# A change to a kernel

A Trainium2 kernel in raw Bass. Each change is traced through the code before it is run; then its result is given, and at the end why.

## The inputs

From the reference program:

~~~python
kernel_name = 'mk_recurrent_d1_jaxref_r8_65c235'
~~~

The reference program's inputs, by name, type and shape:

~~~text
L0_attn_X: float32 [8, 256, 256]
L0_attn_ln_w: float32 [256]
L0_attn_ln_b: float32 [256]
L0_attn_W_in: float32 [256, 768]
L0_attn_b_in: float32 [768]
L0_attn_W_out: float32 [256, 256]
L0_attn_b_out: float32 [256]
L0_ffn_gate_weight: float32 [8, 256]
L0_ffn_gate_up_proj: float32 [8, 1024, 256]
L0_ffn_down_proj: float32 [8, 256, 512]
~~~

## The kernel

This version passes the check below. Parts that the changes do not touch are left out, as marked.

~~~python
from contextlib import ExitStack
import concourse.bass as bass
from concourse import mybir
P = 128
F32 = mybir.dt.float32
F32R = mybir.dt.float32r
I32 = mybir.dt.int32
ALU = mybir.AluOpType
ACT = mybir.ActivationFunctionType
AX_X = mybir.AxisListType.X
B, S, D = 8, 256, 256
NT = B * S // P
TPB = S // P
KD = D // P
E, TOPK = 8, 2
I = 512
KI = I // P
HALF = D // 2
QTR = HALF // 2
JOBS = (TOPK * NT * P + E * (P - 1)) // P
EPS = 1e-5
WARM = 45
XCH = 4
GRP = 2
RW = 3
NA = 4
CREDIT = 16
C_IDENT = 0
C_UPPER = C_IDENT + P
C_COS = C_UPPER + P
C_SIN = C_COS + TPB * QTR
C_REV = C_SIN + TPB * QTR
C_CONT = C_REV + E * NT
C_GRID = C_CONT + E * NT
C_JOB = C_GRID + E * NT
C_ROW = C_JOB + JOBS * E
C_ALL = C_ROW + 3
class Chain:
    def __init__(self, eng, sem):
        self.eng, self.sem, self.start, self.n, self.i, self.per = eng, sem, 0, 0, None, 0
    def enter(self, i, per):
        self.start, self.n, self.i, self.per = self.start + self.n, 0, i, per
    def leave(self, trips):
        assert self.n == self.per, self.n
        self.start, self.n, self.i = self.start + self.per * trips, 0, None
    def link(self, ins):
        ins.then_inc(self.sem, 1)
        self.n += 1
        at = self.start + self.n
        self.eng.wait_ge(self.sem, at if self.i is None else self.i * self.per + at)
def moe_mix_kernel(nc, x, ln_w, ln_b, w_in, b_in, w_out, b_out, w_gate, w_gu, w_dn, consts, out):
    with ExitStack() as ctx:
        def sb(name, shape, dt=F32):
            return ctx.enter_context(nc.sbuf_tensor(name, shape, dt))
        def sem(name):
            return ctx.enter_context(nc.semaphore(name))
        rows_in = nc.dram_tensor("rows_in", [JOBS * P, D], F32, kind="Internal").ap()
        rows_out = nc.dram_tensor("rows_out", [JOBS * P, D], F32, kind="Internal").ap()
        st_gu = sb("st_gu", [P, KD, 2 * I])
        gu_h, gu_l = (sb(n, [P, RW, KD, 2 * I], F32R) for n in ("gu_h", "gu_l"))
        dn_h, dn_l = (sb(n, [P, RW, KI, D], F32R) for n in ("dn_h", "dn_l"))
        win_h, win_l = (sb(n, [P, KD, 3 * D], F32R) for n in ("win_h", "win_l"))
        wout_h, wout_l = (sb(n, [P, KD, D], F32R) for n in ("wout_h", "wout_l"))
        wgate = sb("wgate", [P, KD, E])
        bias = sb("bias", [2, 4 * D], F32R)
        ones2 = sb("ones2", [2, P], F32R)
        lnwb = sb("lnwb", [P, 2, KD])
        lnb2 = sb("lnb2", [P, KD, 2])
        cst = sb("cst", [P, C_ALL])
        ones = sb("ones", [P, P])
        ident = cst[:, C_IDENT:C_IDENT + P]
        upper = cst[:, C_UPPER:C_UPPER + P]
        xs = sb("xs", [P, NT, D])
        xn = sb("xn", [P, NT, D])
        ss = xs
        bns = sb("bns", [P, NT, 6])
        mv = sb("mv", [P, 2, NT, 2])
        eps = sb("eps", [P, 1])
        std = sb("std", [P, 2, NT])
        rstd = sb("rstd", [P, 2, NT])
        ET = E * NT
        xnT = sb("xnT", [P, 2, KD, P])
        pr = sb("pr", [P, ET])
        ex = sb("ex", [P, ET])
        tmp = sb("tmp", [P, ET])
        first = sb("first", [P, ET])
        second = sb("second", [P, ET])
        both = sb("both", [P, ET])
        cum = sb("cum", [P, ET])
        before = sb("before", [P, ET])
        slot = sb("slot", [P, ET])
        rt = sb("rt", [P, 8, NT])
        wts = sb("wts", [P, 2, NT])
        slots_f = sb("slots_f", [P, 2, NT])
        slots_i = sb("slots_i", [P, 2, NT], I32)
        nblk = sb("nblk", [P, E])
        blk_end = sb("blk_end", [P, E])
        blk_beg = sb("blk_beg", [P, E])
        blk_end_i = sb("blk_end_i", [1, E], I32)
# ... lines 100 to 102 left out
        def cutter(tensor, size):
            at = [0]
            def cut(*shape):
                n = 1
                for d in shape:
                    n *= d
                v = tensor[:, at[0]:at[0] + n]
                at[0] += n
                assert at[0] <= size
                names = "abcd"[:len(shape)]
                if len(shape) > 1:
                    v = v.rearrange(f"p ({' '.join(names)}) -> p {' '.join(names)}", **dict(zip(names, shape)))
                return v
            return cut
        work_a = sb("work_a", [P, 4608])
        cut = cutter(work_a, 4608)
        win = cut(KD, 3 * D)
        wout = cut(KD, D)
        brow = cut(4 * D)[0:2, :]
        winf = cut(KD, 3 * D)
        cut = cutter(work_a, 4608)
        h0 = cut(TPB, D)
        qk = cut(2, TPB, 2, D)
        rc = cut(TPB, 2, HALF)
        rs = cut(TPB, 2, HALF)
        kv = cut(TPB, D)
        ksq = cut(2, D)
        cut = cutter(sb("parts_a", [P, 3072], F32R), 3072)
        hT_h, hT_l = (cut(2, TPB, KD, P) for n in range(2))
        yT_h, yT_l = (cut(TPB, KD, P) for n in range(2))
        small = sb("small", [P, 12])
        knorm2, knorm, krec = (small[:, 2 * n:2 * n + 2] for n in range(3))
        amix = small[:, 6:6 + KD]
        work_j = sb("work_j", [P, 4096])
        cut = cutter(work_j, 4096)
        st_dn = cut(KI, D)
        xg = cut(2, D)
        sil = cut(2, I)
        bpart = sil[0:2, :, :].rearrange("p a b -> p (a b)")
        hid = cut(2, I)
        yo = cut(2, D)
        zeros = yo[:, 0, :]
        cut = cutter(sb("parts_j", [P, 3072], F32R), 3072)
        xT_h, xT_l = (cut(2, KD, P) for n in range(2))
        dT_h, dT_l = (cut(2, KI, P) for n in range(2))
        GRING, RING = 8, 4
        cut = cutter(work_j, 4096)
        y1 = cut(GRING, D)
        y2 = cut(GRING, D)
        fo = st_gu[:, 0, :].rearrange("p (u d) -> p u d", u=RING)
        xo = st_gu[:, 1, :].rearrange("p (u d) -> p u d", u=RING)
        bank = [ctx.enter_context(nc.psum_tensor(f"bank{n}", [P, 512], F32)) for n in range(8)]
        s_x = [sem(f"s_x{n}") for n in range(XCH)]; s_cst = sem("s_cst"); s_win = sem("s_win"); s_lnb = sem("s_lnb")
        s_wh = sem("s_wh"); s_wl = sem("s_wl"); s_brow = sem("s_brow"); s_bias = sem("s_bias"); s_wg = sem("s_wg")
        s_stgu = sem("s_stgu"); s_stdn = sem("s_stdn"); s_ready = sem("s_ready"); s_pool = sem("s_pool"); s_zero = sem("s_zero"); s_zfill = sem("s_zfill"); s_scat = sem("s_scat")
        s_xg = [sem(f"s_xg{n}") for n in range(2)]
        s_yst = [sem(f"s_yst{n}") for n in range(2)]
        s_gath = [sem(f"s_gath{n}") for n in range(GRING)]
        s_xo = [sem(f"s_xo{n}") for n in range(RING)]
        s_ost = [sem(f"s_ost{n}") for n in range(RING)]
        s_dve = sem("s_dve"); s_act = sem("s_act")
        s_ones = sem("s_ones"); s_mv = sem("s_mv"); s_std = sem("s_std"); s_ident = sem("s_ident"); s_win_f = sem("s_win_f")
        s_xn = sem("s_xn"); s_bsum = sem("s_bsum"); s_bhi = sem("s_bhi"); s_xTp = sem("s_xTp"); s_xT = sem("s_xT"); s_logit = sem("s_logit")
        s_shift = sem("s_shift"); s_exp = sem("s_exp"); s_pick = sem("s_pick"); s_pos = sem("s_pos")
        s_slots = sem("s_slots"); s_jobs = sem("s_jobs")
        s_h0 = sem("s_h0"); s_hTp = sem("s_hTp"); s_hTh = sem("s_hTh"); s_hTl = sem("s_hTl"); s_qkv = sem("s_qkv")
        s_rot = sem("s_rot"); s_right = sem("s_right"); s_rope = sem("s_rope"); s_kn = sem("s_kn")
        s_kv = sem("s_kv"); s_mix = sem("s_mix"); s_amix = sem("s_amix"); s_qTp = sem("s_qTp")
        s_yTh = sem("s_yTh"); s_yTl = sem("s_yTl"); s_att = sem("s_att"); s_sum = sem("s_sum")
        s_jT = sem("s_jT"); s_jxh = sem("s_jxh"); s_jx = sem("s_jx"); s_gate = sem("s_gate"); s_up = sem("s_up")
        s_sil = sem("s_sil"); s_hid = sem("s_hid"); s_hTq = sem("s_hTq"); s_dTh = sem("s_dTh"); s_dT = sem("s_dT")
        s_down = sem("s_down"); s_yo = sem("s_yo")
        s_f = sem("s_f"); s_g = sem("s_g"); s_o = sem("s_o")
        def wait(eng, s, n):
            eng.wait_ge(s, n + CREDIT)
        def start_at_credit(eng, *sems):
            for s in sems:
                eng.sem_inc(s, CREDIT)
        def bc(ap, n, e=E):
            return ap.rearrange("p (a t) -> p a t", a=1).broadcast_to([P, e, n])
        COMBINED = {b: range((b - NA) * NT // (B - NA), (b - NA + 1) * NT // (B - NA)) for b in range(NA, B)}
        block = ctx.enter_context(nc.Block())
        @block.sync
        def _(sp):
            start_at_credit(sp, *s_xg, *s_yst, *s_xo, *s_ost)
            xch = x.rearrange("(t p) d -> p t d", p=P)
            def load_piece(n):
                tiles = slice(n * NT // XCH, (n + 1) * NT // XCH)
                sp.dma_start(xs[:, tiles, :], xch[:, tiles, :]).then_inc(s_x[n], 16)
            sp.dma_start(ident, consts[:, C_IDENT:C_IDENT + P]).then_inc(s_ident, 16)
            for n in range(XCH):
                load_piece(n)
            sp.dma_start(wgate[:, :, :], w_gate).then_inc(s_wg, 16)
            sp.dma_start(lnwb[:, 0, :], ln_w).then_inc(s_win, 16)
            sp.dma_start(lnwb[:, 1, :], ln_b).then_inc(s_win, 16)
            sp.dma_start(win[:, :, :], w_in).then_inc(s_win, 16)
            sp.dma_start(wout[:, :, :], w_out).then_inc(s_win, 16)
            sp.dma_start(brow[:, 0:3 * D], b_in.broadcast_to([2, 3 * D])).then_inc(s_win, 16)
            sp.dma_start(brow[:, 3 * D:4 * D], b_out.broadcast_to([2, D])).then_inc(s_win, 16)
            sp.dma_start(cst[:, C_UPPER:C_ALL], consts[:, C_UPPER:C_ALL]).then_inc(s_cst, 16)
            sp.wait_ge(s_zero, 1)
            sp.dma_start(rows_in.rearrange("(j p) d -> p j d", p=P),
                         zeros.rearrange("p (a d) -> p a d", a=1).broadcast_to([P, JOBS, D])
                         ).then_inc(s_zfill, 16)
            def load(j, u):
                wait(sp, s_jT, j - 1)
                sp.dma_start(xg[:, u, :], rows_in[bass.ds(j * P, P), :]).then_inc(s_xg[u], 16)
            def store(j, u):
                wait(sp, s_yo, j + 1)
                sp.dma_start(rows_out[bass.ds(j * P, P), :], yo[:, u, :]).then_inc(s_yst[u], 16)
# ... lines 213 to 222 left out
            def load_x(t, u, round_):
                wait(sp, s_ost[u], 16 * round_)
                sp.dma_start(xo[:, u, :], x[bass.ds(t * P, P), :]).then_inc(s_xo[u], 16)
            def store_out(t, u):
                wait(sp, s_o, t + 1)
                sp.dma_start(out[bass.ds(t * P, P), :], xo[:, u, :]).then_inc(s_ost[u], 16)
# ... lines 229 to 241 left out
        def _(pool):
            chain = Chain(pool, s_pool)
            link = chain.link
            pool.memset(eps[:, :], EPS)
            pool.memset(zeros, 0.0).then_inc(s_zero, 1)
            pool.memset(ones2[:, :].bitcast(F32), 1.0)
            pool.memset(ones[:, :], 1.0).then_inc(s_ones, 1)
            pool.wait_ge(s_ones, 1)
            pool.wait_ge(s_x[XCH - 1], 16)
            pool.dma_start(st_gu[:, :, :], w_gu[:, 0, :, :]).then_inc(s_stgu, 16)
            pool.dma_start(st_dn, w_dn[:, 0, :, :]).then_inc(s_stdn, 16)
            pool.wait_ge(s_wh, 1)
            pool.tensor_tensor(win_l[:, :, :], winf, win_h[:, :, :].bitcast(F32), ALU.subtract)
            pool.tensor_tensor(wout_l[:, :, :], wout, wout_h[:, :, :].bitcast(F32), ALU.subtract).then_inc(s_wl, 1)
            def high(out_, in_):
                n = in_.shape[0]
                shape = list(in_.shape)
                one = ones[0:n, 0:1]
                if len(shape) == 3:
                    one = one.rearrange("p (a b) -> p a b", a=1)
                link(pool.tensor_tensor(out_, in_, one.broadcast_to(shape), ALU.mult))
            def split(e):
                w = e % RW
                if e >= RW:
                    pool.wait_ge(s_down, pool.value_load(blk_end_i[0:1, e - RW:e - RW + 1], min_val=0,
                                                         max_val=JOBS) + CREDIT)
                for staged, s_st, hi, lo, src in ((st_gu[:, :, :], s_stgu, gu_h, gu_l, w_gu),
                                                  (st_dn, s_stdn, dn_h, dn_l, w_dn)):
                    pool.wait_ge(s_st, 16 * (e + 1))
                    high(hi[:, w, :, :], staged)
                    ins = pool.tensor_tensor(lo[:, w, :, :], staged, hi[:, w, :, :].bitcast(F32), ALU.subtract)
                    link(ins)
                    if e + 1 < E:
                        pool.dma_start(staged, src[:, e + 1, :, :]).then_inc(s_st, 16)
                pool.sem_inc(s_ready, 1)
            split(0)
            pool.wait_ge(s_slots, 1)
            pool.wait_ge(s_zfill, 16)
            for t in range(NT):
                for c in range(TOPK):
                    pool.indirect_dma_start(
                        rows_in, bass.IndirectOffsetOnAxis(slots_i[:, c, t:t + 1], axis=0),
                        xn[:, t, :], None).then_inc(s_scat, 16)
            pool.wait_ge(s_jobs, 1)
            for e in range(1, E):
                split(e)
            for u in range(2):
                wait(pool, s_yst[u], 16 * ((JOBS + 1 - u) // 2))
            for t in range(NT):
                u = t % GRING
                if t >= GRING:
                    wait(pool, s_f, t - GRING + 1)
                for c, y in enumerate((y1, y2)):
                    pool.indirect_dma_start(
                        y[:, u, :], None,
                        rows_out, bass.IndirectOffsetOnAxis(slots_i[:, c, t:t + 1], axis=0)
                        ).then_inc(s_gath[u], 16)
        @block.scalar
        def _(act):
            start_at_credit(act, s_act, s_xT, s_hTh, s_right, s_kn, s_amix, s_yTh, s_sil, s_jxh, s_dTh, s_yo, s_g)
            def deviations(n, tiles):
                act.wait_ge(s_mv, GRP * n + tiles.start // (NT // GRP) + 1)
                act.activation(std[:, n, tiles], mv[:, n, tiles, 1], ACT.Sqrt, bias=eps[:, 0:1]).then_inc(s_std, 1)
            group = [slice(n * NT // GRP, (n + 1) * NT // GRP) for n in range(GRP)]
            act.wait_ge(s_ones, 1)
            deviations(0, group[0])
            for t in range(NT):
                wait(act, s_xTp, t + 1)
                if t >= 2:
                    wait(act, s_logit, t - 1)
                act.activation(xnT[:, t % 2, :, :], bank[t % 2][:, 0:D], ACT.Copy).then_inc(s_xT, 1)
                if t + 1 < NT and (t + 1) % (NT // GRP) == 0:
                    deviations(0, group[(t + 1) * GRP // NT])
                if t == NT // 2 + 1:
                    act.wait_ge(s_win, 16 * 6)
                    act.activation(lnb2[:, :, :],
                                   lnwb[:, 1, :].rearrange("p (k a) -> p k a", a=1).broadcast_to([P, KD, 2]),
                                   ACT.Copy).then_inc(s_lnb, 1)
            for k in range(KD):
                act.activation(winf[:, k, :], win[:, k, :], ACT.Copy, scale=lnwb[:, 0, k:k + 1])
                act.activation(win_h[:, k, :], win[:, k, :], ACT.Copy, scale=lnwb[:, 0, k:k + 1])
            act.activation(wout_h[:, :, :], wout[:, :, :], ACT.Copy).then_inc(s_wh, 1)
            deviations(1, group[0])
            act.wait_ge(s_bsum, 1)
            act.wait_ge(s_cst, 16)
            act.activation(bias[:, :], brow, ACT.Copy)
            act.activation(bpart, brow, ACT.Copy, scale=cst[0:2, C_ROW + 1:C_ROW + 2]).then_inc(s_bhi, 1)
            act.wait_ge(s_shift, 1)
            act.activation(ex[:, :], tmp[:, :], ACT.Exp).then_inc(s_exp, 1)
            def copy_turned(b, w):
                wait(act, s_hTp, b + 1)
                wait(act, s_qkv, TPB * (b - 1))
                act.activation(hT_h[:, w, :, :, :], bank[0][:, :], ACT.Copy).then_inc(s_hTh, 1)
            def copy_right(b, w, u):
                wait(act, s_qkv, TPB * b + u + 1)
                wait(act, s_qTp, b - 1)
                act.activation(qk[:, w, u, :, HALF:D],
                               bank[1 + u][:, :].rearrange("p (a d) -> p a d", a=2)[:, :, HALF:D],
                               ACT.Copy).then_inc(s_right, 1)
            def mix(b):
                wait(act, s_mix, b + 1)
                act.activation(amix[:, :], bank[4][:, 0:KD], ACT.Copy).then_inc(s_amix, 1)
                wait(act, s_amix, b + 1)
                wait(act, s_qTp, b + 1)
                wait(act, s_att, TPB * b)
                for u in range(TPB):
                    for k in range(KD):
                        ins = act.activation(yT_h[:, u, k, :], bank[5][:, u * D + k * P:u * D + (k + 1) * P],
                                             ACT.Copy, scale=amix[:, k:k + 1])
                ins.then_inc(s_yTh, 1)
            def norms(b, w):
                for u in range(TPB):
                    wait(act, s_rope, TPB * b + u + 1)
                    act.activation(ksq[:, u, :], qk[:, w, u, 1, :], ACT.Square,
                                   accum_out=knorm2[:, u:u + 1]).then_inc(s_act, 1)
                wait(act, s_act, TPB * (b + 1))
                wait(act, s_kv, b)
                act.activation(knorm[:, :], knorm2[:, :], ACT.Sqrt).then_inc(s_kn, 1)
            def step(b, w, ahead=2):
                if ahead >= 1:
                    copy_right(b + 1, 1 - w, 0)
                mix(b)
                if ahead >= 2:
                    copy_turned(b + 2, w)
                if ahead >= 1:
                    copy_right(b + 1, 1 - w, 1)
                    norms(b + 1, 1 - w)
            copy_turned(0, 0)
            copy_turned(1, 1)
            for u in range(TPB):
                copy_right(0, 0, u)
            norms(0, 0)
            deviations(1, group[1])
            with act.Fori(0, NA // 2) as i:
                for w in range(2):
                    step(2 * i + w, w)
            def silu(j, u):
                wait(act, s_gate, j + 1)
                wait(act, s_hid, j - 1)
                act.activation(sil[:, u, :], bank[u][:, :], ACT.Silu).then_inc(s_sil, 1)
            def turned(j, u):
                wait(act, s_jT, j + 1)
                wait(act, s_up, j - 1)
                act.activation(xT_h[:, u, :, :], bank[5][:, 0:D], ACT.Copy).then_inc(s_jxh, 1)
            def hidden(j, u):
                wait(act, s_hTq, j + 1)
                wait(act, s_down, j - 1)
                act.activation(dT_h[:, u, :, :], bank[4][:, :], ACT.Copy).then_inc(s_dTh, 1)
            def result(j, u, round_):
                wait(act, s_down, j + 1)
                wait(act, s_yst[u], 16 * round_)
                act.activation(yo[:, u, :], bank[6][:, 0:D], ACT.Copy).then_inc(s_yo, 1)
            act.wait_ge(s_zfill, 16)
            turned(0, 0)
# ... lines 396 to 417 left out
        def _(pe):
            start_at_credit(pe, s_xTp, s_logit, s_hTp, s_qkv, s_mix, s_qTp, s_att, s_jT, s_gate, s_up,
                            s_hTq, s_down)
            pe.wait_ge(s_ones, 1)
            for n in range(WARM):
                pe.matmul(bank[6][:, 0:P], ones[:, :], ones[:, :], start=True, stop=True)
            pe.wait_ge(s_ident, 16)
            pe.wait_ge(s_wg, 16)
            def turn_x(t, u):
                wait(pe, s_xn, t + 1)
                if t >= 2:
                    wait(pe, s_xT, t - 1)
                for k in range(KD):
                    ins = pe.transpose(bank[u][:, k * P:(k + 1) * P], xn[:, t, k * P:(k + 1) * P], ident)
                ins.then_inc(s_xTp, 1)
            def logits(t, u):
                wait(pe, s_xT, t + 1)
                lg = bank[7][:, 0:ET].rearrange("p (e t) -> p e t", e=E)
                for k in range(KD):
                    ins = pe.matmul(lg[:, :, t], xnT[:, u, k, :], wgate[:, k, :],
                                    start=(k == 0), stop=(k == KD - 1))
                ins.then_inc(s_logit, 1)
# ... lines 440 to 445 left out
            for o, lo, hi in ((bank[2], 0, 2 * D), (bank[3], 2 * D, 3 * D)):
                for k in range(KD):
                    ins = pe.matmul(o[0:2, 0:hi - lo], lnb2[:, k, :], win[:, k, lo:hi],
                                    start=(k == 0), stop=(k == KD - 1))
            ins.then_inc(s_brow, 1)
            def products(o, left, right):
                for k in range(KD):
                    (lh, ll), (rh, rl) = left(k), right(k)
                    for a, c in ((lh, rh), (lh, rl), (ll, rh)):
                        ins = pe.matmul(o, a, c, start=False, stop=(k == KD - 1 and a is ll))
                return ins
            def turn_h(b):
                wait(pe, s_h0, b + 1)
                wait(pe, s_hTl, b)
                for u in range(TPB):
                    for k in range(KD):
                        ins = pe.transpose(bank[0][:, u * D + k * P:u * D + (k + 1) * P],
                                           h0[:, u, k * P:(k + 1) * P], ident)
                ins.then_inc(s_hTp, 1)
            def project(b, w, u):
                t = TPB * b + u
                if u == 0:
                    wait(pe, s_hTl, b + 1)
                    wait(pe, s_rot, TPB * b)
                for o, lo, hi in ((bank[1 + u][:, :], 0, 2 * D), (bank[3 + 3 * u][:, 0:D], 2 * D, 3 * D)):
                    if u == 0 and lo:
                        wait(pe, s_kv, b)
                    pe.matmul(o, ones2[:, :], bias[:, lo:hi], start=True, stop=False)
                    ins = products(o, lambda k: (hT_h[:, w, u, k, :], hT_l[:, w, u, k, :]),
                                   lambda k: (win_h[:, k, lo:hi], win_l[:, k, lo:hi]))
                ins.then_inc(s_qkv, 1)
# ... lines 477 to 490 left out
            def project_out(b):
                wait(pe, s_yTl, b + 1)
                wait(pe, s_sum, TPB * b)
                for u in range(TPB):
                    o = bank[7][:, u * D:(u + 1) * D]
                    pe.matmul(o, ones2[:, :], bias[:, 3 * D:4 * D], start=True, stop=False)
                    products(o, lambda k: (yT_h[:, u, k, :], yT_l[:, u, k, :]),
                             lambda k: (wout_h[:, k, :], wout_l[:, k, :])).then_inc(s_att, 1)
            def step(b, w, ahead=2):
                if ahead >= 1:
                    project(b + 1, 1 - w, 0)
                mix(b, w)
                if ahead >= 2:
                    turn_h(b + 2)
                if ahead >= 1:
                    project(b + 1, 1 - w, 1)
                pe.wait_ge(s_slots, 1)
                project_out(b)
            turn_h(0)
            turn_h(1)
            pe.wait_ge(s_bias, 1)
            pe.wait_ge(s_wl, 1)
            project(0, 0, 0)
            pe.wait_ge(s_pick, 1)
            pe.wait_ge(s_cst, 16)
            pe.matmul(bank[7][:, 0:ET], upper, both[:, :], start=True, stop=False)
            pe.matmul(bank[7][:, 0:ET], ones[:, :], before[:, :], start=False, stop=True)
            pe.matmul(bank[7][:, ET:ET + E], ones[:, :],
                      cum[:, :].rearrange("p (e t) -> p e t", e=E)[:, :, NT - 1],
                      start=True, stop=True).then_inc(s_pos, 1)
            project(0, 0, 1)
            with pe.Fori(0, NA // 2) as i:
                for w in range(2):
                    step(2 * i + w, w)
            wait(pe, s_hTl, NA + 2)
            wait(pe, s_rot, TPB * (NA + 1))
            wait(pe, s_kv, NA + 1)
            wait(pe, s_yTl, NA)
            pe.wait_ge(s_jobs, 1)
            def expert(j):
                return pe.value_load(jobi[0:1, bass.ds(j, 1)], min_val=0, max_val=E - 1)
            def turn(j, u, round_):
                wait(pe, s_xg[u], 16 * (round_ + 1))
                wait(pe, s_jx, j)
                for k in range(KD):
                    ins = pe.transpose(bank[5][:, k * P:(k + 1) * P], xg[:, u, k * P:(k + 1) * P], ident)
                ins.then_inc(s_jT, 1)
# ... lines 538 to 551 left out
            def turn_hidden(j, u):
                wait(pe, s_hid, j + 1)
                wait(pe, s_dT, j)
                for c in range(KI):
                    ins = pe.transpose(bank[4][:, c * P:(c + 1) * P], hid[:, u, c * P:(c + 1) * P], ident)
                ins.then_inc(s_hTq, 1)
            def down(j, u, w):
                wait(pe, s_dTh, j + 1)
                wait(pe, s_yo, j)
                wait(pe, s_dT, j + 1)
                n = 0
                for c in range(KI):
                    hi, lo = (g[:, bass.ds(w, 1), c, :] for g in (dn_h, dn_l))
                    for a, b_ in ((dT_h, hi), (dT_l, hi), (dT_h, lo)):
                        ins = pe.matmul(bank[6][:, 0:D], a[:, u, c, :], b_, start=(n == 0), stop=(n == 3 * KI - 1))
                        n += 1
                ins.then_inc(s_down, 1)
            def ready(e):
                pe.wait_ge(s_ready, e + 1)
                return e % RW
            def job_step(j, u, this, nxt, turned=None):
                at = ready(nxt) if nxt is not None else None
                if nxt is not None:
                    half(j + 1, 1 - u, at, 0)
                turn_hidden(j, u)
                if turned is not None:
                    turn(j + 2, u, turned)
                if nxt is not None:
                    half(j + 1, 1 - u, at, 1)
                after = expert(j + 2) if turned is not None else None
                down(j, u, this % RW)
                return after
# ... lines 584 to 592 left out
            def from_carried():
                return [pe.snap(r, min_val=0, max_val=E - 1) for r in carried]
# ... lines 595 to 601 left out
            for j in range(JOBS - 3, JOBS):
                this, nxt = nxt, job_step(j, j % 2, this, nxt, turned=j // 2 + 1 if j + 2 < JOBS else None)
            wait(pe, s_yo, JOBS)
            for b in range(NA, B):
                step(b, b % 2, ahead=min(2, B - 1 - b))
        @block.vector
        def _(dve):
            chain = Chain(dve, s_dve)
            link = chain.link
            start_at_credit(dve, s_rope, s_xn, s_h0, s_hTl, s_rot, s_kv, s_yTl, s_sum, s_jx, s_hid, s_dT, s_f, s_o)
            def aggregate(n, tiles):
                for t in range(tiles.start, tiles.stop):
                    ins = dve.bn_aggr(mv[:, n, t, :], bns[:, t, :])
                ins.then_inc(s_mv, 1)
            def reciprocals(n, tiles):
                dve.wait_ge(s_std, GRP * n + tiles.start // (NT // GRP) + 1)
                link(dve.reciprocal(rstd[:, n, tiles], std[:, n, tiles]))
            def moments(n, tiles):
                for t in range(tiles.start, tiles.stop):
                    if n == 0 and t % (NT // XCH) == 0:
                        dve.wait_ge(s_x[t * XCH // NT], 16)
                    ins = dve.bn_stats(bns[:, t, :], (xs, xn)[n][:, t, :])
                link(ins)
                aggregate(n, tiles)
            group = [slice(n * NT // GRP, (n + 1) * NT // GRP) for n in range(GRP)]
            for tiles in group:
                moments(0, tiles)
                reciprocals(0, tiles)
                for t in range(tiles.start, tiles.stop):
                    dve.tensor_scalar(xn[:, t, :], xs[:, t, :], mv[:, 0, t, 0:1], rstd[:, 0, t:t + 1],
                                      ALU.subtract, ALU.mult).then_inc(s_xn, 1)
            wait(dve, s_xn, NT)
            moments(1, group[0])
            dve.wait_ge(s_brow, 1)
            dve.wait_ge(s_win, 16 * 6)
            dve.tensor_tensor(brow[:, 0:2 * D], brow[:, 0:2 * D], bank[2][0:2, :], ALU.add)
            dve.tensor_tensor(brow[:, 2 * D:3 * D], brow[:, 2 * D:3 * D], bank[3][0:2, 0:D], ALU.add).then_inc(s_bsum, 1)
            reciprocals(1, group[0])
            def normalise(b):
                wait(dve, s_hTp, b)
                for u in range(TPB):
                    t = TPB * b + u
                    ins = dve.tensor_scalar(h0[:, u:u + 1, :], xn[:, bass.ds(t, 1), :], mv[:, 1, bass.ds(t, 1), 0],
                                            rstd[:, 1, bass.ds(t, 1)], ALU.subtract, ALU.mult)
                ins.then_inc(s_h0, 1)
            def low_turned(b, w):
                wait(dve, s_hTh, b + 1)
                dve.tensor_tensor(hT_l[:, w, :, :, :], bank[0][:, :], hT_h[:, w, :, :, :].bitcast(F32),
                                  ALU.subtract).then_inc(s_hTl, 1)
            def rotate(b, w, u):
                t = TPB * b + u
                wait(dve, s_right, t + 1)
                ab = bank[1 + u][:, :].rearrange("p (a d) -> p a d", a=2)
                for o, c in ((rc, C_COS), (rs, C_SIN)):
                    tab = cst[:, c + u * QTR:c + (u + 1) * QTR].rearrange("p (a b f) -> p a b f", a=1, b=1)
                    ins = dve.tensor_tensor(
                        o[:, u, :, :].rearrange("p a (b f) -> p a b f", b=2),
                        ab[:, :, 0:HALF].rearrange("p a (b f) -> p a b f", b=2),
                        tab.broadcast_to([P, 2, 2, QTR]), ALU.mult)
                ins.then_inc(s_rot, 1)
                wait(dve, s_rot, t + 1)
                dve.tensor_tensor(qk[:, w, u, :, 0:QTR], rc[:, u, :, 0:QTR], rs[:, u, :, QTR:HALF], ALU.subtract)
                dve.tensor_tensor(qk[:, w, u, :, QTR:HALF], rc[:, u, :, QTR:HALF], rs[:, u, :, 0:QTR],
                                  ALU.add).then_inc(s_rope, 1)
            def weigh(b, w):
                wait(dve, s_rope, TPB * (b + 1))
                wait(dve, s_mix, b)
                for u in range(TPB):
                    dve.tensor_tensor(kv[:, u, :], bank[3 + 3 * u][:, 0:D], qk[:, w, u, 1, :], ALU.mult)
                wait(dve, s_kn, b + 1)
                dve.reciprocal(krec[:, :], knorm[:, :]).then_inc(s_kv, 1)
            def low_mixed(b):
                wait(dve, s_yTh, b + 1)
                for u in range(TPB):
                    for k in range(KD):
                        ins = dve.scalar_tensor_tensor(
                            yT_l[:, u, k, :], bank[5][:, u * D + k * P:u * D + (k + 1) * P], amix[:, k:k + 1],
                            yT_h[:, u, k, :].bitcast(F32), ALU.mult, ALU.subtract)
                ins.then_inc(s_yTl, 1)
            def add_input(b):
                wait(dve, s_att, TPB * (b + 1))
                for u in range(TPB):
                    t = TPB * b + u
                    dve.tensor_tensor(ss[:, bass.ds(t, 1), :], bank[7][:, u * D:(u + 1) * D],
                                      xn[:, bass.ds(t, 1), :], ALU.add).then_inc(s_sum, 1)
            def step(b, w, ahead=3):
                if ahead >= 1:
                    rotate(b + 1, 1 - w, 0)
                low_mixed(b)
                if ahead >= 2:
                    low_turned(b + 2, w)
                if ahead >= 3:
                    normalise(b + 3)
                if ahead >= 1:
                    rotate(b + 1, 1 - w, 1)
                    weigh(b + 1, 1 - w)
                add_input(b)
            et = lambda a: a.rearrange("p (e t) -> p e t", e=E)
            te = lambda a: a.rearrange("p (e t) -> p t e", e=E)
            logits = bank[7][:, 0:ET]
            top, total, rtotal, m1, m2, i1, den, rden = (rt[:, n, :] for n in range(8))
            wait(dve, s_logit, NT)
            link(dve.tensor_reduce(top, te(logits), AX_X, ALU.max))
            dve.tensor_tensor(et(tmp[:, :]), et(logits), bc(top, NT), ALU.subtract).then_inc(s_shift, 1)
            dve.wait_ge(s_wh, 1)
            normalise(0)
            dve.wait_ge(s_exp, 1)
            link(dve.tensor_reduce(total, te(ex[:, :]), AX_X, ALU.add))
            link(dve.reciprocal(rtotal, total))
            link(dve.tensor_tensor(et(pr[:, :]), et(ex[:, :]), bc(rtotal, NT), ALU.mult))
            dve.wait_ge(s_bhi, 1)
            dve.scalar_tensor_tensor(bias[:, :], bias[:, :].bitcast(F32), cst[0:2, C_ROW + 2:C_ROW + 3], bpart,
                                     ALU.mult, ALU.add).then_inc(s_bias, 1)
            normalise(1)
            rev = cst[:, C_REV:C_REV + ET]
            dve.wait_ge(s_cst, 16)
            for m, pick in ((m1, first), (m2, second)):
                link(dve.tensor_reduce(m, te(pr[:, :]), AX_X, ALU.max))
                link(dve.tensor_tensor(et(tmp[:, :]), et(pr[:, :]), bc(m, NT), ALU.is_equal))
                link(dve.tensor_tensor(tmp[:, :], tmp[:, :], rev, ALU.mult))
                link(dve.tensor_reduce(i1, te(tmp[:, :]), AX_X, ALU.max))
                link(dve.tensor_tensor(et(pick[:, :]), et(rev), bc(i1, NT), ALU.is_equal))
                if pick is first:
                    link(dve.scalar_tensor_tensor(pr[:, :], first[:, :], -2.0, pr[:, :], ALU.mult, ALU.add))
                    low_turned(0, 0)
                    normalise(2)
            link(dve.tensor_tensor(both[:, :], first[:, :], second[:, :], ALU.add))
            link(dve.tensor_tensor_scan(cum[:, :], cst[:, C_CONT:C_CONT + ET], both[:, :], 0.0, ALU.mult, ALU.add))
            dve.tensor_tensor(before[:, :], cum[:, :], both[:, :], ALU.subtract).then_inc(s_pick, 1)
            link(dve.tensor_tensor(den, m1, m2, ALU.add))
            link(dve.reciprocal(rden, den))
            for c, m in enumerate((m1, m2)):
                link(dve.tensor_tensor(wts[:, c, :], m, rden, ALU.mult))
            low_turned(1, 1)
            dve.wait_ge(s_pos, 1)
            count = bank[7][:, ET:ET + E]
            link(dve.tensor_tensor(et(tmp[:, :]), count.rearrange("p (e a) -> p e a", a=1).broadcast_to([P, E, NT]),
                                   et(cst[:, C_GRID:C_GRID + ET]), ALU.is_gt))
            link(dve.tensor_reduce(nblk[:, :], et(tmp[:, :]), AX_X, ALU.add))
            link(dve.tensor_tensor_scan(blk_end[:, :], ones[:, 0:E], nblk[:, :], 0.0, ALU.mult, ALU.add))
            link(dve.tensor_tensor(blk_beg[:, :], blk_end[:, :], nblk[:, :], ALU.subtract))
            link(dve.tensor_scalar(blk_beg[:, :], blk_beg[:, :], float(P), None, ALU.mult))
            link(dve.tensor_tensor(et(slot[:, :]), et(bank[7][:, 0:ET]),
                                   blk_beg[:, :].rearrange("p (e a) -> p e a", a=1).broadcast_to([P, E, NT]), ALU.add))
            for c, pick in enumerate((first, second)):
                link(dve.tensor_tensor(tmp[:, :], slot[:, :], pick[:, :], ALU.mult))
                link(dve.tensor_reduce(slots_f[:, c, :], te(tmp[:, :]), AX_X, ALU.add))
            dve.tensor_copy(slots_i[:, :, :], slots_f[:, :, :]).then_inc(s_slots, 1)
            dve.wait_ge(s_slots, 1)
            link(dve.tensor_copy(blk_end_i[:, :], blk_end[0:1, :]))
            jt = jobt[:, :].rearrange("p (j e) -> p j e", e=E)
            link(dve.tensor_tensor(jt, cst[0:1, C_JOB:C_JOB + JOBS * E].rearrange("p (j e) -> p j e", e=E),
                                   blk_end[0:1, :].rearrange("p (a e) -> p a e", a=1).broadcast_to([1, JOBS, E]),
                                   ALU.is_ge))
            link(dve.tensor_reduce(jobf[:, :], jt, AX_X, ALU.add))
            dve.tensor_scalar(jobi[:, :], jobf[:, :], float(E - 1), None, ALU.min).then_inc(s_jobs, 1)
            dve.wait_ge(s_wl, 1)
            for u in range(TPB):
                rotate(0, 0, u)
            weigh(0, 0)
            for tiles in group[1:]:
                moments(1, tiles)
                reciprocals(1, tiles)
            with dve.Fori(0, NA // 2) as i:
                for w in range(2):
                    step(2 * i + w, w)
            def turned(j, u):
                wait(dve, s_jxh, j + 1)
                wait(dve, s_up, j - 1)
                dve.tensor_tensor(xT_l[:, u, :, :], bank[5][:, 0:D], xT_h[:, u, :, :].bitcast(F32),
                                  ALU.subtract).then_inc(s_jx, 1)
            def product(j, u):
                wait(dve, s_up, j + 1)
                wait(dve, s_sil, j + 1)
                wait(dve, s_hTq, j - 1)
                dve.tensor_tensor(hid[:, u, :], bank[2 + u][:, :], sil[:, u, :], ALU.mult).then_inc(s_hid, 1)
            def hidden(j, u):
                wait(dve, s_dTh, j + 1)
                wait(dve, s_down, j - 1)
                dve.tensor_tensor(dT_l[:, u, :, :], bank[4][:, :], dT_h[:, u, :, :].bitcast(F32),
                                  ALU.subtract).then_inc(s_dT, 1)
            turned(0, 0)
            turned(1, 1)
# ... lines 785 to 796 left out
            for b in range(NA, B):
                step(b, b % 2, ahead=B - 1 - b)
                for t in COMBINED[b]:
# ... lines 800 to 804 left out
                    dve.scalar_tensor_tensor(fo[:, u, :], y2[:, g, :], wts[:, 1, t:t + 1], fo[:, u, :],
                                             ALU.mult, ALU.add).then_inc(s_f, 1)
                for t in COMBINED[b]:
                    u = t % RING
                    wait(dve, s_g, t + 1)
                    link(dve.tensor_tensor(fo[:, u, :], ss[:, t, :], fo[:, u, :], ALU.mult))
                    wait(dve, s_xo[u], 16 * (t // RING + 1))
                    dve.tensor_tensor(xo[:, u, :], xo[:, u, :], fo[:, u, :], ALU.add).then_inc(s_o, 1)
def _constants():
    import numpy as np
# ... lines 815 to 822 left out
    c[:, C_CONT:C_CONT + E * NT] = np.tile((np.arange(NT) > 0), E)
    c[:, C_GRID:C_GRID + E * NT] = np.tile(P * np.arange(NT), E)
# ... lines 825 to 828 left out
def kernel(**inputs):
# ... lines 830 to 834 left out
    def chunks(w):
        return w.reshape(-1, P, w.shape[-1]).transpose(1, 0, 2)
# ... lines 837 to 852 left out
    for name, v in host.items():
        v = np.ascontiguousarray(v)
        arrays[f"in_{name}"] = v
        args.append(nc.dram_tensor(f"in_{name}", v.shape, mybir.dt.from_np(v.dtype), kind="ExternalInput").ap())
    args.append(nc.dram_tensor("result", (B * S, D), F32, kind="ExternalOutput").ap())
# ... lines 858 to 861 left out
~~~

## The check

Each version is built for the chip and then run in the instruction-level simulator with its race detector on. The run must end, and the outputs must be finite and agree with the reference within bounds. A version can fail by a data race, a semaphore race, a deadlock, NaN or inf, wrong values, a read of memory that it has not written, or a refusal by the build. The simulator fills memory that was never written with NaN and refuses most reads of bytes that still belong to an earlier tile.

## Change 1, to the kernel above

~~~diff
--- before.py
+++ after.py
@@ -19,7 +19,7 @@
 QTR = HALF // 2
 JOBS = (TOPK * NT * P + E * (P - 1)) // P
 EPS = 1e-5
-WARM = 45
+WARM = 34
 XCH = 4
 GRP = 2
 RW = 3
@@ -75,7 +75,10 @@
         ss = xs
         bns = sb("bns", [P, NT, 6])
         mv = sb("mv", [P, 2, NT, 2])
+        sums = sb("sums", [P, 2, NT // 2])
+        dif = sb("dif", [P, NT // 2])
         eps = sb("eps", [P, 1])
+        unused = sb("unused", [P, 1])
         std = sb("std", [P, 2, NT])
         rstd = sb("rstd", [P, 2, NT])
         ET = E * NT
@@ -87,7 +90,7 @@
         second = sb("second", [P, ET])
         both = sb("both", [P, ET])
         cum = sb("cum", [P, ET])
-        before = sb("before", [P, ET])
+        before = ex
         slot = sb("slot", [P, ET])
         rt = sb("rt", [P, 8, NT])
         wts = sb("wts", [P, 2, NT])
@@ -114,6 +117,7 @@
                     v = v.rearrange(f"p ({' '.join(names)}) -> p {' '.join(names)}", **dict(zip(names, shape)))
                 return v
             return cut
+        h0 = sb("h0", [P, TPB, D])
         work_a = sb("work_a", [P, 4608])
         cut = cutter(work_a, 4608)
         win = cut(KD, 3 * D)
@@ -121,7 +125,6 @@
         brow = cut(4 * D)[0:2, :]
         winf = cut(KD, 3 * D)
         cut = cutter(work_a, 4608)
-        h0 = cut(TPB, D)
         qk = cut(2, TPB, 2, D)
         rc = cut(TPB, 2, HALF)
         rs = cut(TPB, 2, HALF)
@@ -161,7 +164,7 @@
         s_xo = [sem(f"s_xo{n}") for n in range(RING)]
         s_ost = [sem(f"s_ost{n}") for n in range(RING)]
         s_dve = sem("s_dve"); s_act = sem("s_act")
-        s_ones = sem("s_ones"); s_mv = sem("s_mv"); s_std = sem("s_std"); s_ident = sem("s_ident"); s_win_f = sem("s_win_f")
+        s_ones = sem("s_ones"); s_mv = sem("s_mv"); s_std = sem("s_std"); s_ident = sem("s_ident"); s_sums = sem("s_sums")
         s_xn = sem("s_xn"); s_bsum = sem("s_bsum"); s_bhi = sem("s_bhi"); s_xTp = sem("s_xTp"); s_xT = sem("s_xT"); s_logit = sem("s_logit")
         s_shift = sem("s_shift"); s_exp = sem("s_exp"); s_pick = sem("s_pick"); s_pos = sem("s_pos")
         s_slots = sem("s_slots"); s_jobs = sem("s_jobs")
@@ -250,9 +253,6 @@
             pool.wait_ge(s_x[XCH - 1], 16)
             pool.dma_start(st_gu[:, :, :], w_gu[:, 0, :, :]).then_inc(s_stgu, 16)
             pool.dma_start(st_dn, w_dn[:, 0, :, :]).then_inc(s_stdn, 16)
-            pool.wait_ge(s_wh, 1)
-            pool.tensor_tensor(win_l[:, :, :], winf, win_h[:, :, :].bitcast(F32), ALU.subtract)
-            pool.tensor_tensor(wout_l[:, :, :], wout, wout_h[:, :, :].bitcast(F32), ALU.subtract).then_inc(s_wl, 1)
             def high(out_, in_):
                 n = in_.shape[0]
                 shape = list(in_.shape)
@@ -275,6 +275,9 @@
                         pool.dma_start(staged, src[:, e + 1, :, :]).then_inc(s_st, 16)
                 pool.sem_inc(s_ready, 1)
             split(0)
+            pool.wait_ge(s_wh, 1)
+            pool.tensor_tensor(win_l[:, :, :], winf, win_h[:, :, :].bitcast(F32), ALU.subtract)
+            pool.tensor_tensor(wout_l[:, :, :], wout, wout_h[:, :, :].bitcast(F32), ALU.subtract).then_inc(s_wl, 1)
             pool.wait_ge(s_slots, 1)
             pool.wait_ge(s_zfill, 16)
             for t in range(NT):
@@ -304,30 +307,31 @@
                 act.activation(std[:, n, tiles], mv[:, n, tiles, 1], ACT.Sqrt, bias=eps[:, 0:1]).then_inc(s_std, 1)
             group = [slice(n * NT // GRP, (n + 1) * NT // GRP) for n in range(GRP)]
             act.wait_ge(s_ones, 1)
+            act.activation(unused[:, :], ones[:, 0:1], ACT.Sqrt)
             deviations(0, group[0])
             for t in range(NT):
                 wait(act, s_xTp, t + 1)
                 if t >= 2:
                     wait(act, s_logit, t - 1)
                 act.activation(xnT[:, t % 2, :, :], bank[t % 2][:, 0:D], ACT.Copy).then_inc(s_xT, 1)
-                if t + 1 < NT and (t + 1) % (NT // GRP) == 0:
-                    deviations(0, group[(t + 1) * GRP // NT])
+                if t == NT // GRP - 3:
+                    deviations(0, group[1])
                 if t == NT // 2 + 1:
                     act.wait_ge(s_win, 16 * 6)
                     act.activation(lnb2[:, :, :],
                                    lnwb[:, 1, :].rearrange("p (k a) -> p k a", a=1).broadcast_to([P, KD, 2]),
                                    ACT.Copy).then_inc(s_lnb, 1)
+            deviations(1, group[0])
+            act.wait_ge(s_shift, 1)
+            act.activation(ex[:, :], tmp[:, :], ACT.Exp).then_inc(s_exp, 1)
             for k in range(KD):
                 act.activation(winf[:, k, :], win[:, k, :], ACT.Copy, scale=lnwb[:, 0, k:k + 1])
                 act.activation(win_h[:, k, :], win[:, k, :], ACT.Copy, scale=lnwb[:, 0, k:k + 1])
             act.activation(wout_h[:, :, :], wout[:, :, :], ACT.Copy).then_inc(s_wh, 1)
-            deviations(1, group[0])
             act.wait_ge(s_bsum, 1)
             act.wait_ge(s_cst, 16)
             act.activation(bias[:, :], brow, ACT.Copy)
             act.activation(bpart, brow, ACT.Copy, scale=cst[0:2, C_ROW + 1:C_ROW + 2]).then_inc(s_bhi, 1)
-            act.wait_ge(s_shift, 1)
-            act.activation(ex[:, :], tmp[:, :], ACT.Exp).then_inc(s_exp, 1)
             def copy_turned(b, w):
                 wait(act, s_hTp, b + 1)
                 wait(act, s_qkv, TPB * (b - 1))
@@ -366,8 +370,19 @@
                 if ahead >= 1:
                     copy_right(b + 1, 1 - w, 1)
                     norms(b + 1, 1 - w)
+            def sum_up(tiles):
+                for t in range(tiles.start, tiles.stop):
+                    for n, f in enumerate((ACT.Copy, ACT.Square)):
+                        if t > group[1].start:
+                            act.wait_ge(s_sums, 2 * (t - group[1].start) + n - 1)
+                        act.activation(xnT[:, n, :, :], xn[:, t, :], f,
+                                       accum_out=sums[:, n, t - group[1].start:t + 1 - group[1].start]
+                                       ).then_inc(s_sums, 1)
+            middle = (group[1].start + NT) // 2
             copy_turned(0, 0)
+            sum_up(slice(group[1].start, middle))
             copy_turned(1, 1)
+            sum_up(slice(middle, NT))
             for u in range(TPB):
                 copy_right(0, 0, u)
             norms(0, 0)
@@ -508,9 +523,6 @@
                 project_out(b)
             turn_h(0)
             turn_h(1)
-            pe.wait_ge(s_bias, 1)
-            pe.wait_ge(s_wl, 1)
-            project(0, 0, 0)
             pe.wait_ge(s_pick, 1)
             pe.wait_ge(s_cst, 16)
             pe.matmul(bank[7][:, 0:ET], upper, both[:, :], start=True, stop=False)
@@ -518,7 +530,10 @@
             pe.matmul(bank[7][:, ET:ET + E], ones[:, :],
                       cum[:, :].rearrange("p (e t) -> p e t", e=E)[:, :, NT - 1],
                       start=True, stop=True).then_inc(s_pos, 1)
-            project(0, 0, 1)
+            pe.wait_ge(s_bias, 1)
+            pe.wait_ge(s_wl, 1)
+            for u in range(TPB):
+                project(0, 0, u)
             with pe.Fori(0, NA // 2) as i:
                 for w in range(2):
                     step(2 * i + w, w)
@@ -632,10 +647,6 @@
                                       ALU.subtract, ALU.mult).then_inc(s_xn, 1)
             wait(dve, s_xn, NT)
             moments(1, group[0])
-            dve.wait_ge(s_brow, 1)
-            dve.wait_ge(s_win, 16 * 6)
-            dve.tensor_tensor(brow[:, 0:2 * D], brow[:, 0:2 * D], bank[2][0:2, :], ALU.add)
-            dve.tensor_tensor(brow[:, 2 * D:3 * D], brow[:, 2 * D:3 * D], bank[3][0:2, 0:D], ALU.add).then_inc(s_bsum, 1)
             reciprocals(1, group[0])
             def normalise(b):
                 wait(dve, s_hTp, b)
@@ -703,15 +714,11 @@
             wait(dve, s_logit, NT)
             link(dve.tensor_reduce(top, te(logits), AX_X, ALU.max))
             dve.tensor_tensor(et(tmp[:, :]), et(logits), bc(top, NT), ALU.subtract).then_inc(s_shift, 1)
-            dve.wait_ge(s_wh, 1)
             normalise(0)
             dve.wait_ge(s_exp, 1)
             link(dve.tensor_reduce(total, te(ex[:, :]), AX_X, ALU.add))
             link(dve.reciprocal(rtotal, total))
             link(dve.tensor_tensor(et(pr[:, :]), et(ex[:, :]), bc(rtotal, NT), ALU.mult))
-            dve.wait_ge(s_bhi, 1)
-            dve.scalar_tensor_tensor(bias[:, :], bias[:, :].bitcast(F32), cst[0:2, C_ROW + 2:C_ROW + 3], bpart,
-                                     ALU.mult, ALU.add).then_inc(s_bias, 1)
             normalise(1)
             rev = cst[:, C_REV:C_REV + ET]
             dve.wait_ge(s_cst, 16)
@@ -722,12 +729,19 @@
                 link(dve.tensor_reduce(i1, te(tmp[:, :]), AX_X, ALU.max))
                 link(dve.tensor_tensor(et(pick[:, :]), et(rev), bc(i1, NT), ALU.is_equal))
                 if pick is first:
+                    dve.wait_ge(s_brow, 1)
+                    dve.wait_ge(s_win, 16 * 6)
+                    dve.tensor_tensor(brow[:, 0:2 * D], brow[:, 0:2 * D], bank[2][0:2, :], ALU.add)
+                    dve.tensor_tensor(brow[:, 2 * D:3 * D], brow[:, 2 * D:3 * D], bank[3][0:2, 0:D], ALU.add).then_inc(s_bsum, 1)
                     link(dve.scalar_tensor_tensor(pr[:, :], first[:, :], -2.0, pr[:, :], ALU.mult, ALU.add))
                     low_turned(0, 0)
                     normalise(2)
             link(dve.tensor_tensor(both[:, :], first[:, :], second[:, :], ALU.add))
             link(dve.tensor_tensor_scan(cum[:, :], cst[:, C_CONT:C_CONT + ET], both[:, :], 0.0, ALU.mult, ALU.add))
             dve.tensor_tensor(before[:, :], cum[:, :], both[:, :], ALU.subtract).then_inc(s_pick, 1)
+            dve.wait_ge(s_bhi, 1)
+            dve.scalar_tensor_tensor(bias[:, :], bias[:, :].bitcast(F32), cst[0:2, C_ROW + 2:C_ROW + 3], bpart,
+                                     ALU.mult, ALU.add).then_inc(s_bias, 1)
             link(dve.tensor_tensor(den, m1, m2, ALU.add))
             link(dve.reciprocal(rden, den))
             for c, m in enumerate((m1, m2)):
@@ -755,13 +769,18 @@
                                    ALU.is_ge))
             link(dve.tensor_reduce(jobf[:, :], jt, AX_X, ALU.add))
             dve.tensor_scalar(jobi[:, :], jobf[:, :], float(E - 1), None, ALU.min).then_inc(s_jobs, 1)
+            assert GRP == 2
+            tiles = group[1]
+            dve.wait_ge(s_sums, NT)
+            link(dve.tensor_scalar(mv[:, 1, tiles, 0], sums[:, 0, :], 1.0 / D, None, ALU.mult))
+            link(dve.tensor_tensor(dif[:, :], mv[:, 1, tiles, 0], mv[:, 1, tiles, 0], ALU.mult))
+            dve.scalar_tensor_tensor(mv[:, 1, tiles, 1], sums[:, 1, :], 1.0 / D, dif[:, :], ALU.mult, ALU.subtract
+                                     ).then_inc(s_mv, 1)
             dve.wait_ge(s_wl, 1)
             for u in range(TPB):
                 rotate(0, 0, u)
             weigh(0, 0)
-            for tiles in group[1:]:
-                moments(1, tiles)
-                reciprocals(1, tiles)
+            reciprocals(1, tiles)
             with dve.Fori(0, NA // 2) as i:
                 for w in range(2):
                     step(2 * i + w, w)
~~~

### Trace

**Step 1. Hunks in order.**
- `WARM` 45 to 34: number of warm-up matmuls into bank 6.
- New buffers `sums` [P,2,8], `dif` [P,8], `unused` [P,1]; `before` becomes a name for `ex`.
- `h0` leaves `work_a` for its own buffer; `qk, rc, rs, kv, ksq` move down 512 floats.
- `s_win_f` replaced by `s_sums`.
- Pool: the `win_l`/`wout_l` block moves after `split(0)`.
- ScalarE: dummy Sqrt; `deviations(0, group[1])` at t=5; `deviations(1, group[0])` and Exp before the weight copies.
- ScalarE: `sum_up`, writing `xnT` and `sums`, around `copy_turned(1, 1)`.
- PE: `project(0,0,0)` moves after the bank 7 matmuls and waits on `s_bias`, `s_wl` there.
- DVE: the brow sums move into the first pick; the wait on `s_wh` goes; the bias product moves after `s_pick`.
- DVE: variance of group 1 from `sums` replaces `moments(1, group[1])`.

**Step 2. Space.** Bytes per partition: st_gu 8192, gu 49152, dn 24576, win 12288, wout 4096, wgate/bias/ones2/lnwb/lnb2 4704, cst 1211·4 = 4844 (JOBS = 39), ones 512, xs and xn 32768, bns/mv/eps/std/rstd 900, xnT 2048, nine ET buffers 4608, rt/wts/slots/nblk group 1024, work_a 18432, parts_a 12288, small 48, work_j 16384, parts_j 12288. That is 209152. The job tables are declared in lines left out; by their use (39·8, 39, 39 words) they add about 1560, giving 210712. Growth is 2048+64+32+4−512 = 1636, so about 212348. The Trainium skill gives about 208 KiB usable, 212992. Rounding small tensors to 32 bytes adds roughly 130. It fits narrowly, as far as the unseen declarations allow.

**Step 3. Does `before = ex` destroy live data?** ScalarE writes `ex` once and signals `s_exp`. DVE reads it for `total` and `pr`; both are linked, so DVE waits for their completion. The later `before` write is on DVE, and PE reads after `s_pick`. No later Exp exists. Closed.

**Step 4. The new overlay of `work_a`.** Old contents: win 0–1536, wout 1536–2048, brow 2048–3072, winf 3072–4608. New: qk 0–2048, rc 2048–2560, rs 2560–3072, kv 3072–3584, ksq 3584–4096.
- qk is first written by `copy_right(0,0,0)` after `s_qkv`. PE's project waits `s_wl` (Pool has read wout, and `s_wh` precedes it) and `s_bias`, and PE's own read of win ended at `s_brow`, awaited by DVE.
- rc and rs over brow: DVE has waited on `s_bhi`, after ScalarE's reads.
- kv over winf: `dve.wait_ge(s_wl, 1)` precedes rotate and weigh. ksq follows `s_rope`, so follows it too.
- `h0` no longer overlaps win, so the removed `s_wh` wait guarded only a vanished overlap. `normalise(b)` still waits `s_hTp` b before reuse.

**Step 5. `s_mv` and `s_std` counts.** DVE increments `s_mv` as (0,g0)=1, (0,g1)=2, (1,g0)=3, the new product=4. ScalarE waits 1, 2 (now at t=5), 3, 4. At t=5 the count 2 needs only DVE's `moments(0, group[1])`, which waits for input DMA and not for later ScalarE work. `s_std` is met at 1, 2, 3, 4 in the same order. The earlier position cannot block.

**Step 6. Start-up order, is there a cycle?**
- DVE: reciprocals(1,g0) needs `s_std` 3, given after ScalarE's sixteen xnT copies; then `s_logit` 16, `s_shift`, `normalise(0)`, `s_exp`. ScalarE runs Exp right after `s_shift`, so this advances.
- `normalise(1)` needs `s_hTp` 1; PE's `turn_h(0)` needs `s_h0` 1. PE issues the brow matmuls first; their entry waits may be in lines left out.
- In the first pick, DVE waits `s_brow` and gives `s_bsum`; ScalarE then does bias and bpart, `s_bhi`, `copy_turned(0,0)`. `low_turned(0,0)` comes after the `s_bsum` increment, so its `s_hTh` 1 arrives.
- `turn_h(1)` needs `s_h0` 2 and `s_hTl` 1; then `normalise(2)` passes at `s_hTp` 2. `s_pick` follows, and PE no longer waits on bias before it.
- DVE's `s_bhi` was already given. `low_turned(1,1)` needs ScalarE's `copy_turned(1,1)`, preceded only by the first half of `sum_up`, which waits on itself.
- `s_pos`, then `s_slots`. Pool's `split(0)` uses staged DMA and `ones`; then `s_wh`, `s_wl`. Project follows. No cycle appears.

**Step 7. PSUM during that order.** Bank 3 and bank 2 hold brow results; project(0,0,0) writes banks 1 and 3, project(0,0,1) banks 2 and 6, all after `s_bias`, which DVE gives after its brow reads. Bank 7: the position matmuls wait on `s_pick`, after DVE's logits reads; DVE reads them after `s_pos` while PE works on banks 1, 2, 3 and 6. `project_out` waits `s_slots`. Bank 0 is reused by `turn_h(0)` only after PE awaited `s_xT` 16 in logits. No bank is shared unordered.

**Step 8. `sum_up`.** xnT slots 0 and 1 were last read by logits 14 and 15; ScalarE has waited on `s_shift`, which follows DVE's `s_logit` 16. `xn` is complete: DVE awaited `s_xn` 16 earlier. Trips: t=8 has no wait and writes both slots; t=9,n=0 waits 1, n=1 waits 2; t=12 (middle) waits 7 and 8; t=15 waits 13 and 14. Each is the earlier write to that slot. Total increments are 16 = NT, matching `dve.wait_ge(s_sums, NT)`.

Each accumulator column is distinct. `accum_out` in `norms` is reused without clearing, so it must replace. Is Copy legal with an accumulator, to a [P,2,128] output? The Trainium skill's activation-table page says the accumulator adds the results along the free dim and works whichever table is read; it does not say how a multi-dimensional output is treated. A small doubt stays there.

**Step 9. Values.** `mv` mean is sum/256, `dif` its square, variance sumsq/256 − dif; the operand order of mult, subtract gives that. `xn` is already normalised, so cancellation is negligible. The mean and dif are linked; the variance signals `s_mv`. ScalarE makes std, and `reciprocals(1, tiles)` precedes the loop. The first use is `normalise(4)` in step 1, tile 8; tiles 0–7 come from `moments(1, group[0])`. `tiles` is group[1] at both uses.

**Step 10. Small items.** The dummy Sqrt reads `ones` after `s_ones`; nothing reads `unused`. Moving Pool's block after `split(0)` touches gu, dn and staging, disjoint from win. The bias product still follows `s_bhi` and reads bpart in `sil`, unused until the experts start.

**Step 11. Forecast.** No fault follows from the printed lines. The riskiest new access is `sum_up` rewriting `xnT`, closed by `s_shift` and by its own `s_sums` waits; next is the overlay of `work_a`, closed by `s_wl` and `s_bhi`. Narrow space and the accumulator's form leave small doubts. A pass is forecast.

Verdict before the run: it passes the check (chance of passing: 85 in 100).

### Result

The version passed the check.

## Why change 1 passed

A near version failed with a data race:

~~~text
RaceCondition: Single-core race (core 0)
WRITE(work_a) without proper synchronization with prior op READ(work_a) which is PE instruction #99, but this WRITE is only synchronized with PE instructions through #98.
Prior Instruction I-1253 :  PE Matmult wait:S[s_lnb]>=1 out=[dt.float32@bank2_set:[[512, 2], [1, 512]]] in=[dt.float32@work_a_set:[[4608, 128], [1, 512]], dt.float32@lnb2_set:[[4, 128], [1, 2]]] start_tensor_calc=True stop_tensor_calc=False tile_size=(128, 32) tile_position=(0, 0) 
[cut]
~~~

From that version to this one:

~~~diff
--- before.py
+++ after.py
@@ -91,5 +91,5 @@
         both = sb("both", [P, ET])
         cum = sb("cum", [P, ET])
-        before = sb("before", [P, ET])
+        before = ex
         slot = sb("slot", [P, ET])
         rt = sb("rt", [P, 8, NT])
@@ -118,4 +118,5 @@
                 return v
             return cut
+        h0 = sb("h0", [P, TPB, D])
         work_a = sb("work_a", [P, 4608])
         cut = cutter(work_a, 4608)
@@ -125,5 +126,4 @@
         winf = cut(KD, 3 * D)
         cut = cutter(work_a, 4608)
-        h0 = cut(TPB, D)
         qk = cut(2, TPB, 2, D)
         rc = cut(TPB, 2, HALF)
@@ -715,5 +715,4 @@
             link(dve.tensor_reduce(top, te(logits), AX_X, ALU.max))
             dve.tensor_tensor(et(tmp[:, :]), et(logits), bc(top, NT), ALU.subtract).then_inc(s_shift, 1)
-            dve.wait_ge(s_wh, 1)
             normalise(0)
             dve.wait_ge(s_exp, 1)
~~~

The weak point is `h0`, written by `normalise(0)`. In the near version `h0 = cut(TPB, D)` put it at floats 0 to 511 of `work_a`, on top of `win`, whose first row `win[:, 0, 0:512]` is the moving operand of the first brow matmul into bank 2. The message names such a matmul as the prior read: bank 2, 512 columns of `work_a`, `start_tensor_calc=True`, so the k = 0 product.

Change 1 moves DVE's `dve.wait_ge(s_brow, 1)` from before `normalise(0)` into the first pick. The near version kept `dve.wait_ge(s_wh, 1)`, but that count comes from ScalarE and orders only its reads of `win`, not PE's. The cut-off message does not print the writer. In the near version only `h0` is written over these floats after the load of `win`, and each later `normalise` first waits on `s_hTp`, which PE gives after its brow matmuls, so the writer is `normalise(0)`. In the starting kernel the early `s_brow` wait protected these bytes.

This version has `h0 = sb("h0", [P, TPB, D])`, so that write no longer touches `win`, and the `s_wh` wait can go. The tensors still laid over the weights are written later, behind `s_brow`, `s_bhi` and `s_wl`.

The rule comes from the message: a write needs synchronisation with the prior read of those bytes. The Trainium skill's architecture page agrees that engines run in parallel and synchronise only through semaphores.

The trace in hindsight. The forecast was right. Step 4 decided it: `h0` no longer overlaps `win`, and the later tensors in `work_a` wait for the old readers. It weighed the removed `s_wh` wait but did not remark that the moved `s_brow` wait had covered PE's read under the old layout; step 11 ranked `sum_up` first instead.

The byte sum of step 2 and the wait counts of steps 5 and 8 recount as written.

Step 2 guessed the left-out job tables, and step 6 left the brow matmuls' entry wait open; the message prints `s_lnb` at 1 for that matmul. The pass settles, in the check, the space doubt and the accumulator's form with a [P, 2, 128] output. On a chip both are not run.

To carry over. When a wait moves later on one engine, list every write it used to precede, and check each overlaid buffer against all engines that read the old bytes; a semaphore from one reader does not cover another reader for which it had not itself waited.
